# A change to a kernel

A Trainium2 kernel in Tile for eight cores. Each change is traced through the code before it is run; then its result is given, and at the end why.

## The inputs

From the reference program:

~~~python
kernel_name = 'mk_xattn_ffn_d1_seqx_r2_e29240'
~~~

The reference program's inputs, by name, type and shape, before any split over the cores:

~~~text
x: bfloat16 [16, 224, 512]
ctx_1024: bfloat16 [16, 750, 512]
L0_xattn_Wq: bfloat16 [512, 512]
L0_xattn_bq: bfloat16 [512]
L0_xattn_Wk: bfloat16 [512, 512]
L0_xattn_bk: bfloat16 [512]
L0_xattn_Wv: bfloat16 [512, 512]
L0_xattn_bv: bfloat16 [512]
L0_xattn_Wo: bfloat16 [512, 512]
L0_xattn_bo: bfloat16 [512]
L0_ffn_w_gate: bfloat16 [1408, 512]
L0_ffn_w_up: bfloat16 [1408, 512]
L0_ffn_w_down: bfloat16 [512, 1408]
~~~

## The kernel

This version passes the check below. Parts that the changes do not touch are left out, as marked.

~~~python
import math
from contextlib import ExitStack
from concourse import bass, mybir
from concourse.masks import make_identity
from concourse.kernels.custom_comms.mesh import tile_mesh_allgather_device
BF = mybir.dt.bfloat16
F32 = mybir.dt.float32
I16 = mybir.dt.int16
I32 = mybir.dt.int32
A = mybir.AluOpType
AF = mybir.ActivationFunctionType
AX = mybir.AxisListType
NB, SQ, SK, D = 2, 224, 750, 512
TP = 112
KP = 125
NKT = 6
# ... lines 17 to 24 stand in the diff
def input_shard_spec():
    all8 = ("core_a", "core_b", "hbm")
    quad = ("core_a", "core_b")
# ... lines 28 to 33 stand in the diff
    }
def bcast(ap, n):
    return ap.unsqueeze(2).broadcast_to([ap.shape[0], ap.shape[1], n])
def kernel(tc, ins, outs):
    nc = tc.nc
    out = outs[0]
    PS = bass.MemoryType.PSUM
    with ExitStack() as stack:
        open_pool = lambda **k: stack.enter_context(tc.tile_pool(**k))
        cp = open_pool(name="const", bufs=1)
        wp = open_pool(name="work", bufs=2)
        psS = open_pool(name="pS", bufs=2, space=PS)
        psA = open_pool(name="pA", bufs=1, space=PS)
        psG = open_pool(name="pG", bufs=3, space=PS)
        early = ExitStack()
        ep = early.enter_context(tc.tile_pool(name="early", bufs=1))
        wnat = {}
        ctx = [ep.tile([KP, NKT, D], BF, name=f"ctx{b}") for b in range(NB)]
        xs = [cp.tile([TP, 2, D], BF, name=f"xin{b}") for b in range(NB)]
        cview = [ins["ctx_1024"][b].rearrange("(t p) d -> p t d", p=KP) for b in range(NB)]
        xview = [ins["x"][b].rearrange("(t p) d -> p t d", p=TP) for b in range(NB)]
        def load_w(name, eng, half):
            if name not in wnat:
                wnat[name] = ep.tile([128, 4, D], BF, name=f"nat_{name}")
# ... lines 58 to 64 stand in the diff
        load_b(0, "bq", nc.scalar)
        load_b(1, "bk", nc.scalar)
        nc.sync.dma_start(out=ctx[0][:, 0:2, :], in_=cview[0][:, 0:2, :])
        nc.sync.dma_start(out=ctx[0][:, 2:4, :], in_=cview[0][:, 2:4, :])
        load_w("Wk", nc.scalar, 0)
        nc.sync.dma_start(out=ctx[0][:, 4:6, :], in_=cview[0][:, 4:6, :])
        load_w("Wq", nc.sync, 0)
        load_w("Wv", nc.sync, 0)
        load_w("Wv", nc.sync, 1)
        W = ep.tile([128, I + IH], BF, name="Wffn")
        wg, wu, wd = ins["L0_ffn_w_gate"], ins["L0_ffn_w_up"], ins["L0_ffn_w_down"]
        Wgu = W[:, 0:I].rearrange("p (t c) -> p t c", c=128)
        nc.sync.dma_start(out=Wgu[:, 0:5, :], in_=wg[0:640, :].rearrange("(t p) c -> p t c", p=128))
        nc.sync.dma_start(out=Wgu[0:64, 5, :], in_=wg[640:704, :])
        nc.sync.dma_start(out=Wgu[64:128, 5, :], in_=wu[0:64, :])
        load_w("Wk", nc.sync, 1)
        load_w("Wq", nc.sync, 1)
        nc.sync.dma_start(out=Wgu[:, 6:11, :], in_=wu[64:704, :].rearrange("(t p) c -> p t c", p=128))
# ... lines 83 to 100 stand in the diff
        nc.vector.memset(mhalf[:], -0.5)
        tasks = []
        def T(eng, fn, *deps, acq=(), rel=(), at=0, mode="full", lag=0):
            t = dict(eng=eng, fn=fn, deps=list(deps), acq=acq, rel=rel, at=at, mode=mode, lag=lag, id=len(tasks), users=[])
            for d in t["deps"]:
                d["users"].append(t)
            tasks.append(t)
            return t
        def order(slots):
            for t in reversed(tasks):
                t["rank"] = min(t["eng"].values()) + t["lag"] + max((u["rank"] + 150 for u in t["users"]), default=0)
            free = dict(slots)
            clock = {e: 0.0 for e in ("PE", "ACT", "DVE", "Pool", "SP")}
            mode = "full"
            left, done, out_, rels = list(tasks), {}, [], []
            while left:
                best = None
                for t in left:
                    if any(d["id"] not in done for d in t["deps"]):
                        continue
                    for e, ns in t["eng"].items():
                        ready = t["at"]
                        for d in t["deps"]:
                            end, de = done[d["id"]]
                            ready = max(ready, end + d["lag"] + (180 if de != e else (0 if e == "PE" else 127)))
                        start = max(ready, max(clock.values()) if e == "ALL" else clock[e])
                        if e == "ALL":
# ... lines 128 to 144 left out
                        key = (when, -t["rank"], t["id"])
# ... lines 146 to 150 left out
                _, t, e, fin, when = best
# ... lines 152 to 165 left out
                else:
                    clock[e] = fin
                    if e == "PE":
                        mode = t["mode"]
# ... lines 170 to 174 left out
        ENG = {"DVE": nc.vector, "ACT": nc.scalar, "Pool": nc.gpsimd}
        def evac(e, o, i):
            (nc.vector.tensor_copy if e == "DVE" else nc.scalar.copy)(o, i)
# ... lines 178 to 184 left out
        def ev32(n):
            return {"DVE": 70 + 1.04 * n, "ACT": act_ns(n)}
        def ev16(n):
            return {"DVE": 60 + 0.53 * n, "ACT": act_ns(n)}
        def mm(cols):
            return {"PE": cols / 1.95}
        R = {}
        WT, ctxTt, WTt = {}, {}, {}
        def transpose_w(name, o, at):
            if name not in WT:
                WT[name] = cp.tile([128, 4, D], BF, name=f"T_{name}")
            key = ("w", name, o)
            def pe(e):
                R[key] = ps = psG.tile([128, 4, 2, 128], BF, name="g")
                for o2 in range(2):
                    for c in range(4):
                        nc.tensor.transpose(ps[:, c, o2, :], wnat[name][:, o + o2, c * 128:(c + 1) * 128], ident[:])
            p = T(mm(8 * 128), pe, acq=("G",), at=at)
            q = T(ev16(1024), lambda e: evac(e, WT[name][:, :, o * 128:(o + 2) * 128], R.pop(key)[:].rearrange("p c o k -> p c (o k)")), p, rel=("G",))
            WTt[name, o] = WTt[name, o + 1] = q
        ctxT = cp.tile([128, 4, NB * SK], BF, name="ctxT")
        def transpose_ctx(b, t, at):
            key = ("c", b, t)
            def pe(e):
                R[key] = ps = psG.tile([128, 4, 2, 128], BF, name="g")
                for t2 in range(2):
                    for c in range(4):
                        nc.tensor.transpose(ps[:, c, t2, :KP], ctx[b][:, t + t2, c * 128:(c + 1) * 128], ident[:KP, :KP])
            def ev(e):
                evac(e, ctxT[:, :, b * SK + t * KP: b * SK + (t + 2) * KP].rearrange("p c (t k) -> p c t k", k=KP), R.pop(key)[:, :, :, :KP])
            p = T(mm(8 * 125), pe, acq=("G",), at=at)
            ctxTt[b, t] = T(ev16(1000), ev, p, rel=("G",))
        def layernorm(src, dst, cost, *deps, at=0):
            k = len(tasks)
            st = wp.tile([TP, 6], F32, name=f"ln_st{k}", bufs=1)
            mv = wp.tile([TP, 2], F32, name=f"ln_mv{k}", bufs=1)
            rs = wp.tile([TP, 1], F32, name=f"ln_rs{k}", bufs=1)
            def stats(e):
                nc.vector.bn_aggr(mv[:], st[:])
                nc.vector.tensor_scalar(rs[:], mv[:, 1:2], 1e-5, None, A.add)
            a = T({"DVE": 602}, lambda e: nc.vector.bn_stats(st[:], src()), *deps, at=at)
            b = T({"DVE": 272}, stats, a)
            c = T({"Pool": 505}, lambda e: nc.gpsimd.tensor_tensor(rs[:], rs[:], mhalf[:TP, :1], A.pow), b)
            return T({"DVE": cost}, lambda e: nc.vector.tensor_scalar(dst(), src(), mv[:, 0:1], rs[:], A.subtract, A.mult), c)
# ... lines 229 to 235 stand in the diff
            xnT[b] = wp.tile([128, 4, 2 * TP], BF, name=f"xnT{b}", bufs=1)
            ln = [layernorm(lambda t=t: xs[b][:, t, :], lambda t=t: xn[:, t, :], 210, at=at) for t in range(2)]
            def pe(e):
                R["x", b] = ps = psG.tile([128, 4, 2, TP], BF, name="g")
                for t in range(2):
                    for c in range(4):
                        nc.tensor.transpose(ps[:, c, t, :], xn[:, t, c * 128:(c + 1) * 128], ident[:TP, :TP])
            p = T(mm(8 * TP), pe, *ln, acq=("G",))
            xnTt[b] = T(ev16(896), lambda e: evac(e, xnT[b][:], R.pop(("x", b))[:].rearrange("p c t k -> p c (t k)")), p, rel=("G",))
        def proj_q(b, o):
            def pe(e):
                R["q", b, o] = pq = psG.tile([128, SQ], F32, name="g")
                for c in range(4):
                    nc.tensor.matmul(pq[:], WT["Wq"][:, c, o * 128:(o + 1) * 128], xnT[b][:, c, :], start=(c == 0), stop=(c == 3))
            p = T(mm(4 * SQ), pe, WTt["Wq", o], xnTt[b], bias_p, acq=("G",))
            Qt[b, o] = T({"DVE": 358, "ACT": act_ns(SQ)}, lambda e: biased(e, QT[:, o, b * SQ:(b + 1) * SQ], R.pop(("q", b, o))[:], biasT[:, o:o + 1]), p, bias_t, rel=("G",))
        def proj_k(b, o):
            Kt[b, o] = []
            for n in range(2):
                s = b * SK + n * 375
                def pe(e, s=s):
                    R["k", o, s] = pk = psG.tile([128, 375], F32, name="g")
                    for c in range(4):
                        nc.tensor.matmul(pk[:], WT["Wk"][:, c, o * 128:(o + 1) * 128], ctxT[:, c, s:s + 375], start=(c == 0), stop=(c == 3))
                p = T(mm(1500), pe, WTt["Wk", o], ctxTt[b, 2 * n], ctxTt[b, 2 * n + 2], bias_p, acq=("G",))
                Kt[b, o].append(T(
# ... lines 262 to 265 left out
            def pe(e):
                R["v", i] = pv = psG.tile([KP, D], F32, name="g")
                for c in range(4):
                    nc.tensor.matmul(pv[:], ctxT[:, c, i * KP:(i + 1) * KP], WT["Wv"][:, c, :], start=(c == 0), stop=(c == 3))
# ... lines 270 to 272 left out
        every = cp.tile([128, 8, SLOT], BF, name="every")
        w_am = ep.tile([128, nblk], F32, name="w_am")
        w_sc = ep.tile([128, nblk], F32, name="w_sc")
        w_rs = ep.tile([128, nblk], F32, name="w_rs")
        Wfq = ep.tile([128, I + IH], BF, name="W_q")
        Wb = W[:, :].rearrange("p (b k) -> p b k", k=16)
        def quant_weights(j, at):
            n3 = 44
            sl = slice(j * n3, (j + 1) * n3)
            am, sc, rs = w_am[:, sl], w_sc[:, sl], w_rs[:, sl]
            key = ("wq", j)
            def scales(e):
                nc.vector.tensor_scalar(sc, am, 1.0 / 6.0, 1e-12, A.mult, A.max)
                nc.vector.reciprocal(rs, sc)
                nc.vector.tensor_scalar(rs, rs, 1.0 - 2.0 ** -20, None, A.mult)
            def scaled(e):
                R[key] = (ep.tile([128, n3, 16], F32, name="w_v", bufs=2), ep.tile([128, n3, 16], F32, name="w_e", bufs=2))
                nc.vector.tensor_tensor(R[key][0][:], Wb[:, sl, :], bcast(rs, 16), A.mult)
            def rounded(e):
                v, g = R[key]
                nc.gpsimd.tensor_tensor(v[:], v[:], g[:], A.add)
                nc.gpsimd.tensor_tensor(v[:], v[:], g[:], A.subtract)
                nc.gpsimd.tensor_tensor(Wfq[:, j * 704:(j + 1) * 704].rearrange("p (b k) -> p b k", k=16), v[:], bcast(sc, 16), A.mult)
            a = T({"DVE": 802}, lambda e: nc.vector.tensor_reduce(am, Wb[:, sl, :], AX.X, A.max, apply_absolute_value=True), at=at)
            a = T({"DVE": 782}, scales, a)
            a = T({"DVE": 802}, scaled, a, acq=("W",))
            a = T({"DVE": 435}, lambda e: nc.vector.tensor_scalar(R[key][1][:].bitcast(I32), R[key][0][:].bitcast(I32), 0x7F800000, None, A.bitwise_and), a)
            a = T({"DVE": 435}, lambda e: nc.vector.tensor_scalar(R[key][1][:], R[key][1][:], 1.0, 1.5 * 2.0 ** 22, A.max, A.mult), a)
# ... lines 301 to 323 stand in the diff
                key = ("P", b, o, kp)
                def scores(e, prs, kp=kp, key=key):
                    R.setdefault(key, {})
                    for pr in prs:
                        R[key][pr] = psS.tile([128, 2, D], F32, name="s")
                    for kk in range(2):
                        kt = b * NKT + 2 * kp + kk
                        for pr in prs:
                            for h in (2 * pr, 2 * pr + 1):
                                nc.tensor.matmul(
                                    R[key][pr][:KP, h % 2, kk * SQ:(kk + 1) * SQ],
                                    KT[32 * h:32 * h + 32, o, kt * KP:(kt + 1) * KP],
                                    QT[32 * h:32 * h + 32, o, b * SQ:(b + 1) * SQ],
                                    start=True, stop=True,
                                )
                def exp(e, pr, key=key):
                    p = wp.tile([KP, 2, 2, SQ], BF, name="P", bufs=PBUFS)
# ... lines 341 to 353 stand in the diff
                if kps[0] == 0:
                    R["av", b, o] = psA.tile([128, 2, SQ], F32, name="av")
                acc = R["av", b, o]
                for kp in kps:
# ... lines 358 to 392 stand in the diff
            gsum = wp.tile([128, 1], F32, name="gsum", bufs=1)
            nc.vector.tensor_scalar(good[:], chk[:, 4 * b:4 * b + 4], SAFE, None, A.is_lt)
            nc.vector.tensor_reduce(gsum[:], good[:], AX.X, A.add)
            R["gsum", b] = gsum
        def sum_good(b):
            R["pf", b] = pf = psG.tile([1, 1], F32, name="g")
            nc.tensor.matmul(pf[:], R["gsum", b][:], ones_f[:], start=True, stop=True)
        def guard(b, sp):
            ok = nc.values_load(
                flags[b][0:1, 0:1], min_val=0, max_val=512,
                skip_runtime_bounds_check_because="the flag is a count of 512 comparisons and only steers a branch",
            )
            with tc.If(ok < 512):
                safe_attention(b, sp)
        def safe_attention(b, sp):
            u = psG.tile([128, D], F32, name="g")
# ... lines 409 to 414 stand in the diff
                nc.vector.tensor_copy(
                    qst[:], QT[:, bass.ds(o, 1), bass.ds(b * SQ + t * TP, TP)].rearrange("p a c -> p (a c)")
                )
                nc.vector.tensor_copy(vst[:], V[:, b * NKT:(b + 1) * NKT, bass.ds(o * 128, 128)])
                for h in range(4):
                    r = slice(32 * h, 32 * h + 32)
                    sc = sp.tile([TP, SK], F32, name="sc", bufs=1)
                    for n in range(2):
                        kst = sp.tile([128, 375], BF, name="kst", bufs=1)
                        ks = slice(b * SK + n * 375, b * SK + (n + 1) * 375)
                        nc.vector.tensor_copy(kst[:], KT[:, bass.ds(o, 1), ks].rearrange("p a c -> p (a c)"))
                        nc.tensor.matmul(s, qst[r, :], kst[r, :], start=True, stop=True)
                        nc.vector.tensor_copy(sc[:, n * 375:(n + 1) * 375], s)
                    mx = sp.tile([TP, 1], F32, name="mx", bufs=1)
                    nc.vector.tensor_reduce(mx[:], sc[:], AX.X, A.max)
                    nc.vector.tensor_scalar(mx[:], mx[:], -sscale, None, A.mult)
                    p = sp.tile([TP, SK], BF, name="p", bufs=1)
                    sm = sp.tile([TP, 1], F32, name="sm", bufs=1)
                    nc.scalar.activation(p[:], sc[:], AF.Exp, bias=mx[:], scale=sscale, accum_out=sm[:])
                    nc.vector.reciprocal(sm[:], sm[:])
                    nc.vector.tensor_scalar(p[:], p[:], sm[:], None, A.mult)
                    for k in range(NKT):
                        nc.tensor.transpose(pt[:, k, :TP], p[:, k * KP:(k + 1) * KP], ident[:TP, :TP])
                    pT = sp.tile([KP, NKT, TP], BF, name="pT", bufs=1)
# ... lines 439 to 451 stand in the diff
                if "ffn" not in pools:
                    early.close()
# ... lines 454 to 477 stand in the diff
            v3 = lambda t: t.rearrange("p (b k) -> p b k", k=16)
            ratio = n / 704.0
            def absmax(e):
                fp = pools["ffn"]
                R[key] = [fp.tile([TP, nb], F32, name=f"q_{x}", bufs=QBUFS) for x in ("am", "sc", "rs")]
                R[key] += [fp.tile([TP, n], BF, name=f"q_{x}", bufs=QBUFS) for x in ("v", "e")]
                nc.vector.tensor_reduce(R[key][0][:], v3(src()), AX.X, A.max, apply_absolute_value=True)
            a = T({"DVE": 70 + 735 * ratio}, absmax, *deps, acq=("Q",))
            a = T({"DVE": 90}, lambda e: nc.vector.tensor_scalar(R[key][1][:], R[key][0][:], 1.0 / 6.0, 1e-12, A.mult, A.max), a)
            a = T({"DVE": 344 * ratio + 20}, lambda e: nc.vector.reciprocal(R[key][2][:], R[key][1][:]), a)
            a = T({"Pool": 1400 * ratio} if "v" in pool else {"DVE": 70 + 735 * ratio}, lambda e: ENG[e].tensor_tensor(
                v3(R[key][3][:]), v3(src()), bcast(R[key][2][:], 16), A.mult), a, rel=free)
            a = T({"DVE": 60 + 190 * ratio}, lambda e: nc.vector.tensor_scalar(
                R[key][4][:].bitcast(I16), R[key][3][:].bitcast(I16), 0x7F80, None, A.bitwise_and), a)
            a = T({"DVE": 60 + 190 * ratio}, lambda e: nc.vector.tensor_scalar(R[key][4][:], R[key][4][:], 1.0, 96.0, A.max, A.mult), a)
            a = T({"DVE": 65 + 370 * ratio}, lambda e: nc.vector.tensor_tensor(R[key][3][:], R[key][3][:], R[key][4][:], A.add), a)
            a = T({"DVE": 65 + 370 * ratio}, lambda e: nc.vector.tensor_tensor(R[key][3][:], R[key][3][:], R[key][4][:], A.subtract), a)
            def last(e):
# ... lines 496 to 514 stand in the diff
            p = T(mm(4 * TP), tr, q, acq=("G",))
            xqTt[g] = T(ev16(448), lambda e: evac(e, xqT[:, :, g * TP:(g + 1) * TP], R.pop(("xq", g))[:]), p, rel=("G",))
        sent = []
        def piece(g, i, hh, lo, hi, shared, after, final):
            k, w = (g, i), hi - lo
            ns = 2 if w > D else 1
            sw = w // ns
            def proj(e, base, act, name):
                R["ps", k, base] = pg = psS.tile([TP, 2, D], F32, name="s")
                for c in range(4):
                    for sub in range(ns):
                        s = base + lo + sub * sw
                        nc.tensor.matmul(
                            pg[:, sub, 0:sw], xqT[:, c, g * TP:(g + 1) * TP], every[:, 2 * c + hh, s:s + sw],
                            start=(c == 0), stop=(c == 3),
                        )
            def act(e, base, func, name):
                R[name, k] = t = pools["ffn"].tile([TP, IH], BF, name=name, bufs=UBUFS)
                nc.scalar.activation(
                    t[:, 0:w].rearrange("p (s c) -> p s c", s=ns), R.pop(("ps", k, base))[:, 0:ns, 0:sw], func)
            def hmul(e):
                R["h", k] = h = pools["ffn"].tile([TP, IH], BF, name="h", bufs=2)
                nc.vector.tensor_tensor(h[:, 0:w], R.pop(("up", k))[:, 0:w], R.pop(("sg", k))[:, 0:w], A.mult)
# ... lines 538 to 557 stand in the diff
                done.append(T({"ACT": act_ns(w)}, lambda e, a=(base, func, name): act(e, *a), p, rel=("S",), acq=(name,)))
# ... lines 559 to 570 stand in the diff
                ths.append(piece(g, k, hh, lo, hi, shared, after, k == len(pieces) - 1))
                if k:
                    ths[k]["deps"].append(ths[0])
                    ths[0]["users"].append(ths[k])
            parts = 1 if g < 3 else 2
            n = D // parts
            def down(e, k, i):
# ... lines 578 to 590 stand in the diff
                if e == "Pool":
                    nc.gpsimd.tensor_tensor(og[:], R.pop(("pe", g))[:], x1[:, g, :], A.add)
                else:
                    nc.vector.tensor_tensor(og[:], R.pop(("pd", g, i))[:], x1[:, g, cols], A.add)
            def drain(e):
                R["pe", g] = t = pools["ffn"].tile([TP, n], F32, name="pe", bufs=1)
                nc.scalar.copy(t[:], R.pop(("pd", g, 0))[:])
            land = (ctxT, KT, V, ctxT)[g][:TP].rearrange("p a c -> p (a c)")[:, :8 * D]
            def gather(e, i):
                R["ga", g, i] = ga = land[:, i * 8 * n:(i + 1) * 8 * n].rearrange("p (r f) -> p r f", r=8)
                tile_mesh_allgather_device(tc, ga, R.pop(("og", g, i))[:], "R p f -> S p R f", replica_groups=GROUPS)
            def store(e, i):
                b, t = divmod(g, 2)
                ov = out[:, :, i * n:(i + 1) * n].rearrange("(r b) (t p) d -> b t p r d", b=2, p=TP)
                nc.sync.dma_start(out=ov[b, t], in_=R.pop(("ga", g, i)))
            before = []
            for i in range(parts):
# ... lines 608 to 614 stand in the diff
                    r = T({"ACT": act_ns(n)}, drain, d, rel=(slot,))
                    r = T({"Pool": 1200}, lambda e, i=i: resid(e, i), r)
                else:
                    r = T({"DVE": 70 + 1.04 * n}, lambda e, i=i: resid(e, i), d, rel=(slot,))
# ... lines 619 to 625 stand in the diff
        def warm(e, i):
            if i == 0:
                R["warm"] = psA.tile([128, 256], F32, name="av")
            nc.tensor.matmul(R["warm"][:], zeros[:, 0:128], zeros[:], start=True, stop=True)
        prev = ()
        for i in range(NWARM):
# ... lines 632 to 639 stand in the diff
        for t, at in zip((0, 2, 4), (3300, 4800, 6400)):
            transpose_ctx(0, t, at)
        transpose_w("Wk", 0, 5600)
        transpose_w("Wq", 0, 7200)
        transpose_w("Wv", 0, 8000)
        transpose_w("Wv", 2, 8800)
        transpose_w("Wk", 2, 10700)
        transpose_w("Wq", 2, 11500)
        wq = [quant_weights(j, at) for j, at in enumerate((9900, 12400, 12900))]
# ... lines 649 to 651 left out
        for t in range(NKT):
            proj_v(0, t)
        for o in range(4):
            attention(0, o)
        norm_x(1, X_AT[1])
        for t in (0, 2, 4):
            transpose_ctx(1, t, 15200)
        for o in range(4):
            proj_k(1, o)
            proj_q(1, o)
        for t in range(NKT):
# ... lines 663 to 680 stand in the diff
~~~

## The check

Each version is built for the chip and then run in the instruction-level simulator with its race detector on. The run must end, and the outputs must be finite and agree with the reference within bounds. A version can fail by a data race, a semaphore race, a deadlock, NaN or inf, wrong values, a read of memory that it has not written, or a refusal by the build. The simulator fills memory that was never written with NaN and refuses most reads of bytes that still belong to an earlier tile. Tile gives a tile its slot at its first write; tiles of one tag take their slots in the order in which the code first writes them, while other ready work may be reordered; a deadlock over slots is found when the kernel is built.

## Change 1, to the kernel above

~~~diff
--- before.py
+++ after.py
@@ -17,8 +17,9 @@
 I = 1408
 IH = 704
 GROUPS = [list(range(8))]
-SLOT = I + 6 * 128
-AVG = (((0, 1, 2),), ((0, 1), (2,)))
+WO = I + 6 * 128
+SLOT = WO + 4 * 64
+AVG = (((0, 1), (2,)), ((0, 1), (2,)))
 SPLIT = 14
 NWARM = 18
 SAFE = 2.0 ** 60
@@ -28,6 +29,7 @@
     return {
         "x": (all8, None, None),
         "ctx_1024": (all8, None, None),
+        "L0_xattn_Wo": (all8, None),
         "L0_ffn_w_gate": ("hbm", quad),
         "L0_ffn_w_up": ("hbm", quad),
         "L0_ffn_w_down": (quad, "hbm"),
@@ -58,7 +60,7 @@
             o = slice(2 * half, 2 * half + 2)
             src = ins[f"L0_xattn_{name}"][:, :].rearrange("(o p) c -> p o c", p=128)
             eng.dma_start(out=wnat[name][:, o, :], in_=src[:, o, :])
-        bias_nat = cp.tile([16, 128], BF, name="bias_nat")
+        bias_nat = cp.tile([12, 128], BF, name="bias_nat")
         def load_b(i, n, eng):
             eng.dma_start(out=bias_nat[4 * i:4 * i + 4, :], in_=ins[f"L0_xattn_{n}"].rearrange("(o p) -> o p", p=128))
         nc.scalar.dma_start(out=xs[0][:], in_=xview[0])
@@ -83,18 +85,16 @@
         nc.sync.dma_start(out=W[:, I:I + IH], in_=wd[:, :])
         nc.sync.dma_start(out=ctx[1][:], in_=cview[1])
         nc.sync.dma_start(out=xs[1][:], in_=xview[1])
-        load_w("Wo", nc.sync, 0)
-        load_w("Wo", nc.sync, 1)
+        wo_nat = ep.tile([64, D], BF, name="wo_nat")
+        nc.sync.dma_start(out=wo_nat[:], in_=ins["L0_xattn_Wo"][:, :])
         ident = cp.tile([128, 128], BF, name="ident")
         make_identity(nc, ident[:])
         load_b(2, "bv", nc.gpsimd)
-        load_b(3, "bo", nc.gpsimd)
-        bo_row = cp.tile([1, D], BF, name="bo_row")
-        nc.gpsimd.dma_start(out=bo_row[:], in_=ins["L0_xattn_bo"].rearrange("(o p) -> o p", o=1))
+        bo_rep = cp.tile([TP, D], BF, name="bo_rep")
+        nc.gpsimd.dma_start(
+            out=bo_rep[:], in_=ins["L0_xattn_bo"].rearrange("(a o) -> a o", a=1).broadcast_to([TP, D]))
         ones = cp.tile([128, 32], BF, name="ones")
         nc.vector.memset(ones[:], 1.0)
-        ones_row = cp.tile([1, 128], BF, name="ones_row")
-        nc.vector.memset(ones_row[:], 1.0)
         ones_f = cp.tile([128, 1], F32, name="ones_f")
         nc.vector.memset(ones_f[:], 1.0)
         mhalf = cp.tile([128, 2], F32, name="mhalf")
@@ -229,7 +229,7 @@
         QT = cp.tile([128, 4, NB * SQ], BF, name="QT")
         KT = cp.tile([128, 4, NB * SK], BF, name="KT")
         V = cp.tile([KP, NB * NKT, D], BF, name="V")
-        biasT = cp.tile([128, 16], F32, name="biasT")
+        biasT = cp.tile([128, 12], F32, name="biasT")
         xnT, xnTt, Kt, Qt, Vt = {}, {}, {}, {}, {}
         def norm_x(b, at):
             xn = wp.tile([TP, 2, D], BF, name=f"xn{b}", bufs=1)
@@ -301,23 +301,38 @@
             return T({"Pool": 4770}, rounded, a, rel=("W",))
         def share_weights(wq):
             send = ep.tile([128, SLOT], BF, name="send")
-            nc.gpsimd.memset(send[:, I + 5 * 128:], 0.0)
             evs = []
-            for t0, n, deps in ((0, 8, wq[:2]), (8, 8, wq[1:]), (16, 1, wq[2:])):
-                w = 128 if n == 8 else 64
-                def pe(e, t0=t0, n=n, w=w):
-                    R["s", t0] = ps = psG.tile([w, n, 128], BF, name="g")
-                    for t in range(n):
-                        nc.tensor.transpose(ps[:, t, :], Wfq[:, (t0 + t) * 128:(t0 + t) * 128 + w], ident[:])
-                p = T(mm(n * 128), pe, *deps, acq=("G",))
-                evs.append(T(ev16(n * 128), lambda e, t0=t0, n=n, w=w: evac(
-                    e, send[0:w, t0 * 128:(t0 + n) * 128], R.pop(("s", t0))[:].rearrange("p t k -> p (t k)")), p, rel=("G",)))
-            return T({"Pool": 300}, lambda e: tile_mesh_allgather_device(
-                tc, every[:], send[:], "R p f -> S p R f", replica_groups=GROUPS), *evs, lag=18000)
+            for t0, deps in ((0, wq[:2]), (8, wq[1:])):
+                def pe(e, t0=t0):
+                    R["s", t0] = ps = psG.tile([128, 8, 128], BF, name="g")
+                    for t in range(8):
+                        nc.tensor.transpose(ps[:, t, :], Wfq[:, (t0 + t) * 128:(t0 + t + 1) * 128], ident[:])
+                p = T(mm(8 * 128), pe, *deps, acq=("G",))
+                evs.append(T(ev16(8 * 128), lambda e, t0=t0: evac(
+                    e, send[:, t0 * 128:(t0 + 8) * 128], R.pop(("s", t0))[:].rearrange("p t k -> p (t k)")), p, rel=("G",)))
+            def tail(e):
+                R["s", "t"] = ps = psG.tile([128, 4, 128], BF, name="g")
+                nc.tensor.transpose(ps[:, 0, :], Wfq[:, 1984:2112], ident[:])
+                nc.tensor.transpose(ps[0:64, 1, :], Wfq[:, 2048:2112], ident[:])
+                for c in range(4):
+                    nc.tensor.transpose(ps[:, 2 + c // 2, c % 2 * 64:c % 2 * 64 + 64], wo_nat[:, c * 128:(c + 1) * 128], ident[:64, :64])
+            def tail_out(e):
+                ps = R.pop(("s", "t"))
+                evac(e, send[64:128, 2048:2176], ps[64:128, 0, :])
+                evac(e, send[0:64, 2048:2176], ps[0:64, 1, :])
+                evac(e, send[:, WO:SLOT], ps[:, 2:4, :].rearrange("p t k -> p (t k)"))
+            p = T(mm(512), tail, wq[2], acq=("G",), at=17500)
+            evs.append(T({"DVE": 450, "ACT": 600}, tail_out, p, rel=("G",)))
+            t = T({"Pool": 300}, lambda e: tile_mesh_allgather_device(
+                tc, every[:], send[:], "R p f -> S p R f", replica_groups=GROUPS), *evs, lag=20000)
+            def join(e):
+                blk = every[64:128, :, I + 640:I + 768].rearrange("p (c two) k -> p c two k", two=2)
+                ENG[e].tensor_copy(blk[:, :, 0, :], blk[:, :, 1, :])
+            return t, T({"Pool": 600, "DVE": 200}, join, t)
         OT = cp.tile([128, 4, NB * SQ], BF, name="OT")
         chk = cp.tile([128, 8], F32, name="chk")
         sscale = 1.0 / math.sqrt(32.0)
-        OTt, exps, last_s, avs_t = {}, [], [], []
+        OTt, check_t, exps, last_s, avs_t = {}, {}, [], [], []
         def attention(b, o):
             done = []
             for kp in range(3):
@@ -341,13 +356,19 @@
                     nc.scalar.activation(
                         p[:].rearrange("p j k q -> p j (k q)"), R[key][pr][:KP, :, 0:2 * SQ], AF.Exp, scale=sscale
                     )
-                    R[key][pr] = p
+                    R[key][pr] = [p, None]
+                def pair(e, pr, key=key):
+                    p = R[key][pr]
+                    p[1] = wp.tile([KP, 2, SQ], BF, name="PP", bufs=PPBUFS)
+                    ENG[e].tensor_tensor(p[1][:], p[0][:, :, 0, :], p[0][:, :, 1, :], A.add)
                 ready = [*Kt[b, o], Qt[b, o], *avs_t[-2:-1]]
                 ex = []
                 for prs in ((0, 1),) if 3 * len(avs_t) + kp < SPLIT else ((0,), (1,)):
                     s = T(mm(448), lambda e, prs=prs, f=scores: f(e, prs), *ready, *last_s, acq=("S",) * len(prs), mode="row")
                     last_s[:] = [s]
-                    ex += [T({"ACT": 798}, lambda e, pr=pr, f=exp: f(e, pr), s, rel=("S",), acq=("P",)) for pr in prs]
+                    for pr in prs:
+                        x = T({"ACT": 798}, lambda e, pr=pr, f=exp: f(e, pr), s, rel=("S",), acq=("P",))
+                        ex.append(T({"Pool": 980, "DVE": 310}, lambda e, pr=pr, f=pair: f(e, pr), x, acq=("PP",)))
                 exps.extend(ex)
                 done += ex
             def av(e, kps):
@@ -358,35 +379,47 @@
                     P = R.pop(("P", b, o, kp))
                     for kk in range(2):
                         kt = 2 * kp + kk
-                        for which in range(2):
-                            for h in range(4):
-                                col = (o * 4 + h) * 32
-                                lhsT = V[:, b * NKT + kt, col:col + 32] if which == 0 else ones[:KP, :]
-                                nc.tensor.matmul(
-                                    acc[32 * h:32 * h + 32, which, :], lhsT, P[h // 2][:, h % 2, kk, :],
-                                    start=(kt == 0 and which == 0), stop=(kt == NKT - 1), skip_group_check=True,
-                                )
+                        for h in range(4):
+                            col = (o * 4 + h) * 32
+                            nc.tensor.matmul(
+                                acc[32 * h:32 * h + 32, 0, :], V[:, b * NKT + kt, col:col + 32], P[h // 2][0][:, h % 2, kk, :],
+                                start=(kt == 0), stop=(kt == NKT - 1), skip_group_check=True,
+                            )
+                    for h in range(4):
+                        nc.tensor.matmul(
+                            acc[32 * h:32 * h + 32, 1, :], ones[:KP, :], P[h // 2][1][:, h % 2, :],
+                            start=False, stop=(kp == 2), skip_group_check=True,
+                        )
             prev = None
             for kps in AVG[-1] if (b, o) == (1, 3) else AVG[0]:
                 deps = done[2 * kps[0]:2 * kps[-1] + 2] + [Vt[b, t] for t in range(2 * kps[0], 2 * kps[-1] + 2)] + ([prev] if prev else [])
-                prev = T(mm(896 * len(kps)), lambda e, kps=kps: av(e, kps), *deps,
-                         acq=("A",) * (kps[0] == 0), rel=("P", "P") * len(kps), mode="col")
+                prev = T(mm(672 * len(kps)), lambda e, kps=kps: av(e, kps), *deps,
+                         acq=("A",) * (kps[0] == 0), rel=("P", "P", "PP", "PP") * len(kps), mode="col")
             avs_t.append(prev)
             def save(e):
                 R["avs", b, o] = avs = wp.tile([128, 2, SQ], F32, name="avs", bufs=2)
                 evac(e, avs[:], R.pop(("av", b, o))[:])
             def recip(e):
-                R["rec", b, o] = rec = wp.tile([128, SQ], F32, name="rec", bufs=1)
+                R["rec", b, o] = rec = wp.tile([128, SQ], F32, name="rec", bufs=2)
                 nc.vector.reciprocal(rec[:], R["avs", b, o][:, 1, :])
             def scale(e):
+                ENG[e].tensor_tensor(OT[:, o, b * SQ:(b + 1) * SQ], R["avs", b, o][:, 0, :], R["rec", b, o][:], A.mult)
+            def check(e):
                 avs, rec = R.pop(("avs", b, o)), R.pop(("rec", b, o))
-                nc.vector.tensor_tensor(OT[:, o, b * SQ:(b + 1) * SQ], avs[:, 0, :], rec[:], A.mult)
                 nc.vector.tensor_tensor_reduce(
                     avs[:, 0, :], avs[:, 1, :], rec[:], 1.0, 0.0, A.add, A.max, chk[:, 4 * b + o:4 * b + o + 1]
                 )
+            def bias(e):
+                dst = OT[:, o, b * SQ:(b + 1) * SQ]
+                if e == "ACT":
+                    nc.scalar.activation(dst, dst, AF.Identity, bias=biasT[:, 8 + o:9 + o])
+                else:
+                    ENG[e].tensor_scalar(dst, dst, biasT[:, 8 + o:9 + o], None, A.add)
             c = T(ev32(448), save, prev, rel=("A",), acq=("N",))
             d = T({"DVE": 1470}, recip, c)
-            OTt[b, o] = T({"DVE": 620}, scale, d, rel=("N",))
+            m = T({"DVE": 300, "Pool": 560}, scale, d)
+            check_t[b, o] = T({"DVE": 310}, check, m, rel=("N",))
+            OTt[b, o] = T({"Pool": 350, "DVE": 130, "ACT": 250}, bias, m)
         flags = [cp.tile([1, 1], I32, name=f"flag{b}") for b in range(NB)]
         def count_good(b):
             good = wp.tile([128, 4], F32, name="good", bufs=1)
@@ -409,6 +442,8 @@
             s, po = u[:TP, 0:375], u[:, 0:TP]
             pt = u[:KP, :].bitcast(BF).rearrange("p (k c) -> p k c", c=128)
             with tc.For_i(0, 4, 1) as o, tc.For_i(0, 2, 1) as t:
+                bst = sp.tile([128, 1], F32, name="bst", bufs=1)
+                nc.vector.tensor_copy(bst[:], biasT[:, bass.ds(8 + o, 1)])
                 qst = sp.tile([128, TP], BF, name="qst", bufs=1)
                 vst = sp.tile([KP, NKT, 128], BF, name="vst", bufs=1)
                 ost = sp.tile([128, TP], BF, name="ost", bufs=1)
@@ -439,13 +474,13 @@
                     nc.vector.tensor_copy(pT[:], pt[:, :NKT, :TP])
                     for k in range(NKT):
                         nc.tensor.matmul(po[r, :], vst[:, k, r], pT[:, k, :], start=(k == 0), stop=(k == NKT - 1))
-                    nc.vector.tensor_copy(ost[r, :], po[r, :])
+                    nc.vector.tensor_scalar(ost[r, :], po[r, :], bst[r, :], None, A.add)
                 nc.vector.tensor_copy(
                     OT[:, bass.ds(o, 1), bass.ds(b * SQ + t * TP, TP)].rearrange("p a c -> p (a c)"), ost[:]
                 )
         pools = {}
         def checkpoint(b, *before):
-            a = T({"DVE": 280}, lambda e: count_good(b), *[OTt[b, o] for o in range(4)])
+            a = T({"DVE": 280}, lambda e: count_good(b), *[check_t[b, o] for o in range(4)])
             p = T({"PE": 30}, lambda e: sum_good(b), a, acq=("G",))
             f = T({"DVE": 65}, lambda e: nc.vector.tensor_copy(flags[b][:], R.pop(("pf", b))[:]), p, rel=("G",))
             def emit(e):
@@ -454,24 +489,14 @@
                     pools["ffn"] = open_pool(name="ffn", bufs=2, reuse_waits="tile")
                 guard(b, pools["ffn"])
             f["lag"] = 700
-            return T({"ALL": 1000}, emit, f, *before, acq=("G",), rel=("G",))
-        cvec = cp.tile([TP, D], F32, name="cvec")
+            return T({"ALL": 1000}, emit, f, *[OTt[b, o] for o in range(4)], *before, acq=("G",), rel=("G",))
         x1 = cp.tile([TP, 4, D], F32, name="x1")
         xqT = cp.tile([128, 4, 4 * TP], BF, name="xqT")
         xbt, xqTt = {}, {}
-        def bias_const():
-            bvr = ep.tile([128, 4, TP], BF, name="bvr")
-            def pe(e):
-                R["pc"] = pc = psG.tile([TP, D], F32, name="g")
-                for c in range(4):
-                    nc.tensor.matmul(pc[:], bvr[:, c, :], WT["Wo"][:, c, :], start=(c == 0), stop=False)
-                nc.tensor.matmul(pc[:], ones_row[:, :TP], bo_row[:], start=False, stop=True)
-            a = T({"Pool": 500}, lambda e: nc.gpsimd.tensor_copy(bvr[:], bcast(biasT[:, 8:12], TP)), bias_t)
-            p = T(mm(2560), pe, a, WTt["Wo", 0], WTt["Wo", 2], acq=("G",))
-            c = T(ev32(512), lambda e: evac(e, cvec[:], R.pop("pc")[:]), p, rel=("G",))
+        def x_bias():
             for g in range(4):
                 xbt[g] = T({"Pool": 1200}, lambda e, g=g: nc.gpsimd.tensor_tensor(
-                    x1[:, g, :], xs[g // 2][:, g % 2, :], cvec[:], A.add), c, at=X_AT[g // 2])
+                    x1[:, g, :], xs[g // 2][:, g % 2, :], bo_rep[:], A.add), at=X_AT[g // 2])
         def quant(src, dst, nb, *deps, free=(), pre=None, pool="q"):
             n = nb * 16
             key = ("Q", len(tasks))
@@ -496,19 +521,21 @@
                 q = R.pop(key)
                 ENG[e].tensor_tensor(v3(dst()), v3(q[3][:]), bcast(q[1][:], 16), A.mult)
             return T({"Pool": 1330 * ratio} if "q" in pool else {"DVE": 70 + 735 * ratio}, last, a, rel=("Q",), **(pre or {}))
-        def wo_ln(g, ok):
+        def wo_ln(g, ok, shared):
             b = g // 2
             xn2 = wp.tile([TP, D], BF, name=f"xn2_{g}", bufs=1)
             xq = wp.tile([TP, D], BF, name=f"xq_{g}", bufs=1)
             def pe(e):
                 R["wo", g] = po = psG.tile([TP, D], F32, name="g")
                 for c in range(4):
-                    nc.tensor.matmul(po[:], OT[:, c, g * TP:(g + 1) * TP], WT["Wo"][:, c, :], start=(c == 0), stop=(c == 3))
+                    nc.tensor.matmul(
+                        po[:], OT[:, c, g * TP:(g + 1) * TP], every[:, :, WO + c * 64:WO + (c + 1) * 64],
+                        start=(c == 0), stop=(c == 3))
             def tr(e):
                 R["xq", g] = ps = psG.tile([128, 4, TP], BF, name="g")
                 for c in range(4):
                     nc.tensor.transpose(ps[:, c, :], xq[:, c * 128:(c + 1) * 128], ident[:TP, :TP])
-            p = T(mm(2048), pe, ok, *[OTt[b, o] for o in range(4)], WTt["Wo", 0], WTt["Wo", 2], acq=("G",))
+            p = T(mm(2048), pe, ok, shared, *[OTt[b, o] for o in range(4)], acq=("G",))
             a = T({"DVE": 602}, lambda e: nc.vector.tensor_tensor(x1[:, g, :], R.pop(("wo", g))[:], x1[:, g, :], A.add), p, xbt[g], rel=("G",))
             n = layernorm(lambda: x1[:, g, :], lambda: xn2[:], 340, a)
             q = quant(lambda: xn2[:], lambda: xq[:], 32, n)
@@ -538,20 +565,25 @@
             def hq():
                 R["hq", k] = t = pools["ffn"].tile([TP, IH], BF, name="hq", bufs=3)
                 return t[:, 0:w]
-            chunks = [(j, min(128, hi - j * 128)) for j in range(lo // 128, (hi + 127) // 128)]
-            full = sum(n == 128 for _, n in chunks)
+            first, full, tail = lo // 128, (hi - lo) // 128, hi == IH
+            if full * 128 + lo > 640:
+                full -= 1
             def tr(e):
                 R["th", k] = ps = psG.tile([128, 6, TP], BF, name="g")
                 t = R.pop(("hq", k))
-                for j, n in chunks:
-                    nc.tensor.transpose(ps[:n, j - lo // 128, :], t[:, j * 128 - lo:j * 128 - lo + n], ident[:TP, :TP])
+                for j in range(full):
+                    nc.tensor.transpose(ps[:, j, :], t[:, j * 128:(j + 1) * 128], ident[:TP, :TP])
+                if tail:
+                    m = 64 if hh == 0 else 128
+                    nc.tensor.transpose(ps[0:m, full, :], t[:, w - m:w], ident[:TP, :TP])
             def ev(e):
                 if ("hqT", g) not in R:
                     R["hqT", g] = pools["ffn"].tile([128, 2, 6, TP], BF, name="hqT", bufs=HBUFS)
-                ps, t, j0 = R.pop(("th", k)), R["hqT", g], lo // 128
-                evac(e, t[:, hh, j0:j0 + full, :], ps[:, 0:full, :])
-                if full < len(chunks):
-                    evac(e, t[0:64, hh, j0 + full, :], ps[0:64, full, :])
+                ps, t = R.pop(("th", k)), R["hqT", g]
+                evac(e, t[:, hh, first:first + full, :], ps[:, 0:full, :])
+                if tail:
+                    r = slice(64 * hh, 64 * hh + 64)
+                    evac(e, t[r, 0, 5, :], ps[r, full, :])
             done = []
             for base, func, name in ((0, AF.Silu, "sg"), (IH, AF.Identity, "up")):
                 p = T(mm(4 * w), lambda e, a=(base, func, name): proj(e, *a), xqTt[g], shared, *after, acq=("S",))
@@ -559,12 +591,12 @@
             m = T({"DVE": 65 + 0.526 * w}, hmul, *done, acq=("h",), rel=("sg", "up"))
             pool = ("vq", "vq", "vq", "q")[g] if not final or g < 3 else ""
             q = quant(lambda: R["h", k][:, 0:w], hq, w // 16, m, free=("h",), pool=pool, pre=dict(acq=("hq",)))
-            p = T(mm(len(chunks) * TP), tr, q, acq=("G",), rel=("hq",))
+            p = T(mm((full + tail) * TP), tr, q, acq=("G",), rel=("hq",))
             cost = {"ACT": act_ns(full * TP) + 150} if g < 3 else {"ACT": act_ns(full * TP) + 150, "DVE": 60 + 0.53 * full * TP + 120}
             t = T(cost, ev, p, acq=("H",) * (i == 0), rel=("G",))
-            t["chunks"] = (hh, chunks)
+            t["chunks"] = [(hh, j) for j in range(first, first + full)] + [(0, 5)] * (tail and hh)
             return t
-        def ffn(g, shared, after):
+        def ffn(g, shared, joined, after):
             ths = []
             pieces = ((0, 0, IH), (1, 0, IH)) if g < 3 else ((0, 0, IH), (1, 0, 384), (1, 384, IH))
             for k, (hh, lo, hi) in enumerate(pieces):
@@ -578,13 +610,12 @@
                 if k == 0:
                     R["pd", g, i] = psA.tile([TP, n], F32, name="av") if i == 0 else psG.tile([TP, n], F32, name="g")
                 pd = R["pd", g, i]
-                hh, chunks = ths[k]["chunks"]
-                for j, w in chunks:
-                    rhs = every[:w, :, I + j * 128:I + (j + 1) * 128].rearrange("p (c two) k -> p c two k", two=2)
+                for hh, j in ths[k]["chunks"]:
+                    rhs = every[:, :, I + j * 128:I + (j + 1) * 128].rearrange("p (c two) k -> p c two k", two=2)
                     rhs = rhs[:, 4 * i // parts:4 * (i + 1) // parts, hh, :]
                     nc.tensor.matmul(
-                        pd[:], R["hqT", g][:w, hh, j, :], rhs, start=(k == 0 and j == 0),
-                        stop=(k == len(ths) - 1 and j == chunks[-1][0]))
+                        pd[:], R["hqT", g][:, hh, j, :], rhs, start=(k == 0 and j == 0),
+                        stop=(k == len(ths) - 1 and (hh, j) == ths[k]["chunks"][-1]))
             def resid(e, i):
                 R["og", g, i] = og = pools["ffn"].tile([TP, n], BF, name="og")
                 cols = slice(i * n, (i + 1) * n)
@@ -608,7 +639,7 @@
                 slot = ("A", "G")[i]
                 for k, th in enumerate(ths):
                     last = k == len(ths) - 1
-                    d = T(mm(len(th["chunks"][1]) * n), lambda e, k=k, i=i: down(e, k, i), th, *before,
+                    d = T(mm(len(th["chunks"]) * n), lambda e, k=k, i=i: down(e, k, i), th, joined, *before,
                           acq=(slot,) * (k == 0), rel=("H",) * (last and i == parts - 1))
                     before = [d]
                 if g < 2:
@@ -619,7 +650,7 @@
                 t = T({"Pool": 400}, lambda e, i=i: gather(e, i), r, *sent, lag=1000 + 4000 // parts)
                 sent[:] = [t]
                 T({"SP": 600}, lambda e, i=i: store(e, i), t, lag=4000)
-        PBUFS, QBUFS, UBUFS, HBUFS = 11, 5, 2, 3
+        PBUFS, PPBUFS, QBUFS, UBUFS, HBUFS = 9, 6, 5, 2, 3
         X_AT = (4000, 16000)
         zeros = ep.tile([128, 256], BF, name="zeros")
         nc.vector.memset(zeros[:], 0.0)
@@ -632,8 +663,8 @@
             prev = (T({"PE": 213}, lambda e, i=i: warm(e, i), *prev, at=700, acq=("A",) * (i == 0), rel=("A",) * (i == NWARM - 1)),)
         prev[0]["lag"] = 1e6
         def load_bias(e):
-            R["pb"] = pb = psG.tile([128, 16], BF, name="g")
-            nc.tensor.transpose(pb[:], bias_nat[:], ident[:16, :16])
+            R["pb"] = pb = psG.tile([128, 12], BF, name="g")
+            nc.tensor.transpose(pb[:], bias_nat[:], ident[:12, :12])
         bias_p = T({"PE": 30}, load_bias, acq=("G",), at=6400)
         bias_t = T({"DVE": 81}, lambda e: nc.vector.tensor_copy(biasT[:], R.pop("pb")[:]), bias_p, rel=("G",))
         norm_x(0, X_AT[0])
@@ -663,18 +694,16 @@
             proj_v(1, t)
         for o in range(4):
             attention(1, o)
-        transpose_w("Wo", 0, 16800)
-        transpose_w("Wo", 2, 17600)
-        bias_const()
-        shared = share_weights(wq)
-        ok0 = checkpoint(0, shared, WTt["Wo", 0], WTt["Wo", 2], ctxTt[1, 0], ctxTt[1, 2], ctxTt[1, 4])
+        x_bias()
+        shared, joined = share_weights(wq)
+        ok0 = checkpoint(0, shared, ctxTt[1, 0], ctxTt[1, 2], ctxTt[1, 4])
         ok1 = checkpoint(1)
         for g in range(4):
-            wo_ln(g, (ok0, ok1)[g // 2])
+            wo_ln(g, (ok0, ok1)[g // 2], shared)
         for g in range(4):
-            ffn(g, shared, last_s)
+            ffn(g, shared, joined, last_s)
         stack.enter_context(tc.manual_schedule())
-        slots = dict(G=3, S=2, A=1, P=PBUFS, N=2, W=2, Q=QBUFS, h=2, hq=3, sg=UBUFS, up=UBUFS, H=HBUFS)
+        slots = dict(G=3, S=2, A=1, P=PBUFS, PP=PPBUFS, N=2, W=2, Q=QBUFS, h=2, hq=3, sg=UBUFS, up=UBUFS, H=HBUFS)
         plan = order(slots)
         for _, _, t, e in plan:
             t["fn"](e)
~~~

### Trace

1. The hunks in order.
- Constants: `WO` = 1408+768 = 2176, `SLOT` = 2432; `AVG` splits every head group in two; `L0_xattn_Wo` is sharded eight ways.
- Loads: `bias_nat` [12,128], `wo_nat` [64,512], `bo_rep` [112,512]; the Wo halves, `bo_row` and `ones_row` go.
- `biasT` has 12 columns.
- `share_weights`: tail transposes in one "g" bank, Wo slices in `send`, and a new `join` that writes `every`.
- Attention: `pair` writes tag "PP"; `av` takes denominators from it; `rec` gets 2 bufs; `check` and `bias` are new tasks.
- Safe path: `bst`. Checkpoint: new dependency lists. `bias_const` becomes `x_bias`.
- `wo_ln` reads `every`; FFN tail chunks of both halves merge into `hqT[:, 0, 5, :]`.
- Pool counts: P 11 to 9, PP 6.

2. Sharding order. Is rank r's Wo slice where the matmul expects it? Down and gate use index `2 * c + hh`, with c from `quad` and hh from "hbm"; `all8` is (core_a, core_b, hbm), so its index is the same 2c+hh. Rank r holds output rows 64r to 64r+63, and `wo_nat[:, c*128:(c+1)*128]` transposes to [128 inputs, 64 outputs] at row 2+c//2, column c%2*64. Flattened, chunk c is at `WO + c*64`. The rhs `every[:, :, WO + c * 64:WO + (c + 1) * 64]` is [128,8,64], with column r*64+k. It agrees with `po` [112,512], which is one bank.

3. Is `send` fully written now that the memset is gone? The two loops write columns 0:1024 and 1024:2048. `tail_out` writes 2048:2176 in partitions 64:128 and in 0:64, and 2176:2432 everywhere. 2432 columns are covered. Sources: `ps[64:128, 0, :]` is the transpose of Wfq columns 1984+64 = 2048 to 2111; `ps[0:64, 1, :]` is the same columns; rows 2 and 3 get four 64-wide blocks. The unwritten `ps[64:128, 1, :]` is never read. Its 1024 bytes fit a bank; two-byte runs are 64 or 128 long on 4-byte starts, the form in which the Trainium skill's PSUM page says each transposed element lands at its own address. `wq[2]` covers Wfq 1408:2112, so that dependency suffices.

4. `join`: `blk = every[64:128, :, I + 640:I + 768]`, 2048:2176; it copies the odd ranks' upper halves over the even ranks'. Even slot 2c then holds half-0 tail rows in 0:64 and half-1 tail rows in 64:128. Both operands start at partition 64 in SBUF, legal on Pool and DVE. Might a down matmul precede it? `d` lists `joined`, and Tile orders accesses to `every`. `wo_ln` reads other columns (2176 on).

5. FFN pieces. (0,0,704): full = 5, 5*128+0 = 640 is not above 640, tail true, m = 64; chunks (0,0)..(0,4) and `[(0, 5)] * 0`. (1,0,704): full 5, m = 128, so `t[:, 576:704]` puts hidden 640..703 in rows 64:128; chunks (1,0)..(1,4),(0,5). g=3: (1,0,384) has full 3 and no tail; (1,384,704) has w = 320, first 3, full 2, chunks (1,3),(1,4),(0,5). `ev` writes rows 0:64 of `[0,5]` from hh=0 and 64:128 from hh=1. Could (0,5) be read half written? The last `down` follows the earlier ones through `before`, and k=0 waits on `ths[0]`; both halves are written. `start` is only at k=0, j=0; `stop` only at the final chunk.

6. `av` accumulation. `acc` is 448 fp32, 1792 bytes, one bank. For kt=0, each h starts its quadrant 32h, clearing all 512 columns' bits there. The V matmuls of kt=0,1 set columns 0:224. Then the ones matmul with `start=False` meets clear bits in columns 224:448 and overwrites; kp=1,2 add. Does h=1's start harm h=0? The PSUM page gives the clear as bank by written quadrants, so no. The last kp=2 sets stop. PP is P[...,0,:]+P[...,1,:], the sum over the two key tiles for the same head, so three matmuls cover six tiles. bf16 rounding of the pair sums is a relative error of a few thousandths, averaged over 375 pairs.

7. Names: `R[key][pr] = [p, None]` comes in `exp`, `pair` fills index 1, `av` reads [0] and [1]. `done` gets one pair task per pr, so its slices 2kp..2kp+1 keep their length and imply the exp. `av` frees P and PP.

8. Can P=9 and PP=6 jam? The first group needs four of each, the second two. Scores form a chain through `last_s`, and S=2 keeps exps near that order, so the oldest six pairs include the four required. A pair that grabs PP out of order would have to overtake an earlier-ready one. The selection lines are partly left out; the visible key prefers earlier starts, then higher rank.

9. `rec` and `avs`: `save` acquires N (2), `check` releases it after `scale` (dep m). `check` overwrites `avs[:, 0, :]` only after `scale` read it. Two recs live at most, two bufs. `bias` runs in place after `scale`; `biasT[:, 8+o]` holds bv[o*128+p], matching OT's partition 32h+d. Normalised weights sum to one, so adding bv there equals the old bv·Wo term; bo now comes through `bo_rep`. The scalar is fp32 [128,1], admitted as a pointer operand on ACT and DVE; the Trainium skill does not say for Pool.

10. Checkpoint: `count_good` needs chk, hence `check_t`; emit needs final OT, hence the added OTt. The safe path overwrites OT with its own bias, so bv is not doubled; 8+o reaches 11 of 12 columns. `early.close()` must follow wo_nat's last use: `shared` depends on the evac after `tail`. No other Wo transposes remain to wait for.

11. Bias transpose: [12,128] with `ident[:12, :12]` to [128,12]; all 12 rows are loaded by three calls. `bo_rep` broadcasts a DRAM row, a repeated source, which is permitted.

12. Space per partition. const: every +4096, T_Wo −4096, bo_rep +1024, bo_row −1024, ones_row −256, cvec −2048, about −2300. work: P −3584, PP +5376, rec +896 = +2688. Net about +400 while ffn is live; early shrinks by over 3 KiB. The total cannot be formed, and the growth is small.

13. Forecast: no fault was found. The riskiest new access is the ones matmul with `start=False`, closed by `start=(kt == 0)` in the same quadrant; next is the merged tail, closed by `joined` in `down`. What remains open is slot scheduling in unprinted lines and a small space growth. A pass is expected.

Verdict before the run: it passes the check (chance of passing: 79 in 100).

### Result

The version passed the check.

## Why change 1 passed

A near version deadlocked:

~~~text
concourse.bass_interp.DeadlockException: Deadlock detected!
Tile rec_1508 (needed by I-1509, InstReciprocal from kernel.py::404) is waiting for a slot of tag 'rec' (without tag= or offset=, a tile's tag is its name) of pool 'work' (bufs=1); all of that tag's slots are held by rec_1392.
If the tiles on a line above must be live at the same time, raise bufs= for their tag or give some of them another tag.
Core 0, ins I-1527, InstTensorTensor from kernel.py::363 deadlocked waiting for instruction I-1509, InstReciprocal from kernel.py::404 to start in instruction I-1527
[cut]
~~~

From that version to this one:

~~~diff
--- before.py
+++ after.py
@@ -401,5 +401,5 @@
                 evac(e, avs[:], R.pop(("av", b, o))[:])
             def recip(e):
-                R["rec", b, o] = rec = wp.tile([128, SQ], F32, name="rec", bufs=1)
+                R["rec", b, o] = rec = wp.tile([128, SQ], F32, name="rec", bufs=2)
                 nc.vector.reciprocal(rec[:], R["avs", b, o][:, 1, :])
             def scale(e):
~~~

The tightest place is the lifetime of `rec`. The change takes `check` out of the old `scale` task, and `check` still reads `rec`, so the tile now lives until `check` runs. The planner's dictionary has no entry for `rec`: only `N=2` limits it, because `save` has `acq=("N",)` and `check` has `rel=("N",)`. Up to two head groups may therefore stand between `save` and `check`, each with a live `rec`. `name="rec", bufs=2` gives Tile as many slots as the planner allows.

The near version differs only in `bufs=1`. Its message says `rec_1508`, needed by the reciprocal I-1509, waits for the one slot held by `rec_1392`. Under `manual_schedule` the plan fixes the order. Likely the next `recip` was planned on DVE ahead of the `check` that would end `rec_1392`; the message names I-1527, a tensor-tensor instruction (likely a `pair` add), as waiting for I-1509 to start. The message does not name that `check`.

The earlier kernel also had `bufs=1`, but there one DVE task did both reads of `rec` and then freed `N`, so no separate late reader existed. The rule comes from the message and the code: a tag needs as many `bufs` as the plan holds tiles of it live at once where only a later instruction on the engine that waits for the slot would free it, and the planner's own limit is the number that is safe for any plan.

On a chip. No chip run of this version is shown, and a pass in the simulator leaves that open.

The trace in hindsight. Step 9 decided it: N released by `check`, "Two recs live at most, two bufs". The near run shows that this count is what matters. Step 8 rested on selection lines left out, and on a guess that pairs are issued near score order; the pass settles its P and PP doubt for this plan only. The pass also settles the space doubt of step 12, whose figures recount to -2304 for const, +2688 for work and +384 net. Step 9's doubt about a Pool pointer scalar stays open: `bias` may be planned on Pool, DVE or ACT, and the plan that chose is not printed.

To carry over. When a task is split so that a later piece still reads a tile, compare that tile's `bufs` with the number of instances that the hand-made schedule's own slots let be live until the last reader.
